# A change to a kernel

A Trainium2 kernel in raw Bass. Each change is traced through the code before it is run; then its result is given, and at the end why.

## The inputs

The reference program's inputs, by name, type and shape:

~~~text
x: float32 [6250, 128]
src: int32 [100000]
dst: int32 [100000]
edge_attr_16: float32 [100000, 16]
L0_gnn_Wk: float32 [128, 128]
L0_gnn_bk: float32 [128]
L0_gnn_Wq: float32 [128, 128]
L0_gnn_bq: float32 [128]
L0_gnn_Wv: float32 [128, 128]
L0_gnn_bv: float32 [128]
L0_gnn_Wa: float32 [128, 128]
L0_gnn_ba: float32 [128]
L0_gnn_rel_att: float32 [8, 16, 16]
L0_gnn_rel_msg: float32 [8, 16, 16]
L0_gnn_rel_pri: float32 [8]
L0_gnn_skip: float32 [1]
L1_gnn_We: float32 [16, 128]
L1_gnn_be: float32 [128]
L1_gnn_W1: float32 [4, 128, 128]
L1_gnn_b1: float32 [4, 128]
L1_gnn_W2: float32 [4, 128, 128]
L1_gnn_b2: float32 [4, 128]
L1_gnn_gamma: float32 [4, 128]
L1_gnn_beta: float32 [4, 128]
L2_gnn_W1: float32 [128, 128]
L2_gnn_b1: float32 [128]
L2_gnn_W2: float32 [128, 128]
L2_gnn_b2: float32 [128]
L3_gnn_W: float32 [128, 128]
L3_gnn_W_self: float32 [128, 128]
~~~

## The kernel

This version passes the check below. Parts that the changes do not touch are left out, as marked.

~~~python
from contextlib import ExitStack
import itertools
import numpy as np
import concourse.bass as bass
from concourse import mybir
def build_program(nc, t, out):
    f32, i32 = mybir.dt.float32, mybir.dt.int32
    ALU, ACT, AX = mybir.AluOpType, mybir.ActivationFunctionType, mybir.AxisListType
    ds = bass.ds
    P = 128
    N, D = t["x"].shape
    E, ED = t["edge_attr_16"].shape
    LAYERS = t["L1_gnn_W1"].shape[0]
    HEADS, DK = t["L0_gnn_rel_att"].shape[:2]
    J = 4
    CHUNK = J * P
    CHUNKS = -(-E // CHUNK)
    EP = CHUNKS * CHUNK
    WINDOWS = -(-N // P)
    NP = WINDOWS * P
    PAD_DST = NP - 1
    assert PAD_DST >= N
    STEPS = CHUNKS + WINDOWS - 1
    LAST = STEPS
    assert STEPS % 2 == 0 and CHUNKS % 4 == 0 and WINDOWS % 2 == 1
    RING = 7
    GROUP = 7
    assert CHUNKS % RING == 0 and WINDOWS % GROUP == 0
    FLAT = EP // P
    FH = J * HEADS
# ... lines 31 to 34 left out
    CHUNK_, SLOT_, WIN_, GROUP_, END_ = (0, 255), (8, 7), (11, 63), (17, 7), (20, 1)
    UNROLL = 4
    BEFORE = 1
    ROWS = 2 * UNROLL
    assert LAST % UNROLL == 0 and GROUP >= UNROLL
    assert CHUNKS <= 255 and RING <= 7 and WINDOWS < 63 and WINDOWS // GROUP < 8
    assert LAST + ROWS <= 2 * P
    HALVES = ((0, 4), (4, 7))
    assert HALVES[-1][1] == GROUP
    N_ONEHOT = LAST + 2
    N_STEP = LAST + 1
    N_AGG = LAST
    ctx = ExitStack()
    with ctx:
        def sb(name, shape, dt=f32):
            return ctx.enter_context(nc.sbuf_tensor(name, shape, dt))
        def pb(name, shape, dt=f32):
            return ctx.enter_context(nc.psum_tensor(name, shape, dt))
        def sem(name):
            return ctx.enter_context(nc.semaphore(name))
# ... lines 55 to 57 left out
        attr_d = dram("edge_attr_padded", (EP, ED))
# ... lines 59 to 62 left out
        v_d = dram("value_rows_by_edge", (CHUNKS, P, J * D))
        score_d = dram("scores_by_edge", (EP * HEADS,))
        weight_d = dram("weights_by_edge", (EP * HEADS,))
        attr_sorted_d = dram("edge_attr_sorted", (EP, ED))
        gate_d = dram("gates_by_edge", (CHUNKS, P, J * D))
        x_res = sb("x_res", [P, WINDOWS, D])
        h_res = sb("h_res", [P, WINDOWS, D])
        kv_words = RING * J * 2 * D
        sums = sb("sums", [P, max(WINDOWS * AGGW, kv_words)])
        agg = sums[:, 0:WINDOWS * AGGW].rearrange("p (w k) -> p w k", k=AGGW)
        kv_rows = sums[:, 0:kv_words].rearrange("p (s j d) -> p s j d", s=RING, j=J)
        score = sb("score", [P, CHUNKS, FH])
# ... lines 75 to 77 left out
        rows = sb("rows", [P, RING * J * COLS])
        ring = rows[:, 0:RING * CHUNK].rearrange("p (s j d) -> p s j d", s=RING, j=J)
        dst_rows = rows[:, 0:RING * CHUNK].rearrange("p (s e) -> p s e", s=RING)
        vals = rows[:, :].rearrange("p (s j k) -> p s j k", s=RING, j=J)
        gates = q_res[:, :, :].rearrange("p w d -> p (w d)")[:, 0:RING * J * D]\
            .rearrange("p (s j d) -> p s j d", s=RING, j=J)
        assert D == P
        onehots = sb("onehots", [P, 4, J, P])
        onehot, msg = onehots[:, 0:2], onehots[:, 2:4]
        onehot_t = onehot
        gate = sb("gate", [P, 2, J, D])
        group_y = gate[:, :, :, :].rearrange("p u j d -> p (u j) d")[:, 0:GROUP]
# ... lines 90 to 94 left out
        score_words = score[:, :, :].rearrange("p c k -> p (c k)")
        self_u = score_words[:, 0:GROUP_WORDS].rearrange("p (w d) -> p w d", d=D)
        self_t = score_words[:, GROUP_WORDS:2 * GROUP_WORDS]
        node_u = nodes[:, 0:2 * D].rearrange("p (u d) -> p u d", d=D)
        node_t = nodes[:, GROUP_WORDS:GROUP_WORDS + 2 * D].rearrange("p (u d) -> p u d", d=D)
        w_qkv = nodes[:, 2 * D:5 * D].rearrange("p (a d) -> p a d", d=D)
# ... lines 101 to 107 stand in the diff
        dst_ch = sb("dst_ch", [P, CHUNKS * J])
        agg_words = sums[:, :]
        int_flat = agg_words[:, 0:FLAT].bitcast(i32)
        src_flat = agg_words[:, FLAT:3 * FLAT].bitcast(i32).rearrange("p (t i) -> p t i", t=2)
        cmp = agg_words[:, 3 * FLAT:3 * FLAT + CHUNKS]
        dst_words = rows[:, :]
        same_prev = dst_words[:, 0:FLAT]
        same_next = dst_words[:, FLAT:2 * FLAT]
        from_left = dst_words[:, 2 * FLAT:3 * FLAT]
        from_right = dst_words[:, 3 * FLAT:4 * FLAT]
        sort_mine = rows[:, 0:FLAT]
# ... lines 119 to 125 stand in the diff
        edge_nb = sb("edge_nb", [P, 2])
        iota_f = sb("iota_f", [P, P])
        ident = sb("ident", [P, P])
        node_id = sb("node_id", [P, WINDOWS + 1])
        win_base = sb("win_base", [P, WINDOWS + 1])
        iota_chunk = sb("iota_chunk", [P, CHUNKS])
# ... lines 132 to 134 left out
        free_at = sb("free_at", [1, CHUNKS], i32)
# ... lines 136 to 155 left out
        zero_col = sb("zero_col", [P, 1])
        silu_of_zero = sb("silu_of_zero", [P, 2])
        root_all = sb("root_all", [P, 2, WINDOWS])
        rden = sb("rden", [P, GROUP, HEADS])
        kv_out = gate[:, :, 0:2, :].rearrange("p u j d -> p u (j d)")
# ... lines 161 to 169 left out
        w_edge = sb("w_edge", [P, J, D])
# ... lines 171 to 176 left out
        zeros = sb("zeros", [P, (EP - E) * ED // P])
# ... lines 178 to 184 left out
        ps_t = [pb("ps_t0", [P, 512]), pb("ps_t1", [P, 512])]
# ... lines 186 to 244 left out
        products_made = sem("products_made")
        partial_made = sem("partial_made")
        score_added = sem("score_added")
        weighted = sem("weighted")
        ones_set = sem("ones_set")
        segsum_ready = sem("segsum_ready")
# ... lines 251 to 257 stand in the diff
        node_in_ready = sem("node_in_ready")
        node_turned = sem("node_turned")
        node_t_ready = sem("node_t_ready")
        node_mm1_ready = sem("node_mm1_ready")
        node_h_ready = sem("node_h_ready")
# ... lines 263 to 278 left out
        ea_loaded = [sem("ea_loaded0"), sem("ea_loaded1")]
        ea_turned = sem("ea_turned")
        ea_copied = sem("ea_copied")
        waits_alone = {e: sem(f"waits_alone_{e}") for e in ("pe", "act", "dve", "pool", "sp")}
        out_stored = sem("out_stored")
# ... lines 284 to 289 stand in the diff
        def wait_alone(eng, name, semaphore, value):
            eng.wait_ge(semaphore, value).then_inc(waits_alone[name], 1)
        def one_before(value, count):
            return nc.s_assert_within(value - 1, 0, count - 2, skip_runtime_bounds_check_because="it is inside an If of value != 0")
        class Chain:
            def __init__(self, eng, semaphore, base=0):
                self.eng, self.sem, self.base, self.n = eng, semaphore, base, 0
            def __call__(self, ins, alone=False):
                ins.then_inc(self.sem, 1)
                self.n += 1
                if alone:
                    wait_alone(self.eng, "dve", self.sem, self.base + self.n)
                else:
                    self.eng.wait_ge(self.sem, self.base + self.n)
        load_no = itertools.count()
        class StepRow:
            def __init__(self, rows, at):
                self.rows, self.at = rows, at
            def get(self, field, most, step=0):
                shift, mask = field
                value = (self.rows[self.at + step] >> shift) & mask
# ... lines 311 to 326 stand in the diff
                    if behind is not None and n + 1 in behind:
                        turn_ = StepRow(rows_, UNROLL + BEFORE)
                        with eng.If(turn_.ends(-1 - UNROLL)):
                            behind[n + 1](turn_.get(GROUP_, GROUPS - 1, -1 - UNROLL))
                if after is not None:
# ... lines 332 to 337 stand in the diff
            body(0, 0, 0)
            body(1, 1, 0)
            with engine_loop(eng, 1, WINDOWS // 2) as i:
                body(i * 2, 0, i)
                body(i * 2 + 1, 1, i)
            body(WINDOWS - 1, 0, WINDOWS // 2)
        def each_chunk(eng, slots, body):
            for r in range(slots):
                body(r, r, 0)
            with engine_loop(eng, 1, CHUNKS // slots - 1) as g:
                for r in range(slots):
                    body(g * slots + r, r, g)
            for r in range(slots):
                body(CHUNKS - slots + r, r, CHUNKS // slots - 1)
        def is_first(s):
            return isinstance(s, int) and s == 0
        def if_unsorted(eng, name):
            eng.wait_ge(order_known, 1)
            flag = eng.alloc_register(f"{name}_unsorted")
            eng.load([flag], unsorted[0:1, 0:1])
            return eng.If(eng.snap(flag, min_val=0, max_val=EP) != 0)
# ... lines 359 to 361 left out
        def loads_once():
# ... lines 363 to 376 left out
            for h in range(HEADS):
                for n, name in enumerate(("L0_gnn_rel_att", "L0_gnn_rel_msg")):
                    L.append((rel[DK * h:DK * h + DK, n, DK * h:DK * h + DK], t[name][h]))
            for j in range(J):
                L.append((w_edge[ED * j:ED * j + ED, j, :], t["L1_gnn_We"]))
                L.append((w_edge[J * ED:J * ED + 1, j, :],
# ... lines 383 to 387 left out
        def _(sp):
# ... lines 389 to 429 left out
            sp.dma_start(dst_ch[:, :].rearrange("p (c j) -> p c j", j=J),
                         dst_d.rearrange("(c p j) -> p c j", p=P, j=J)).then_inc(dst_ch_loaded, 16)
# ... lines 432 to 435 left out
            sp.dma_start(tab_d[1].rearrange("(p w) d -> p (w d)", p=P),
                         score[:, :, :].rearrange("p c k -> p (c k)")[:, 0:WINDOWS * D]).then_inc(table_cleared, 16)
            def store_kv(w, u, turn):
# ... lines 439 to 444 left out
            idx_by_chunk = src_d.rearrange("t (c p j) -> t c p j", p=P, j=J)
            dst_by_chunk = dst_d.rearrange("(c a i) -> c a i", a=1, i=CHUNK)
            by_chunk = lambda d: d.rearrange("(c p k) -> p c k", p=P, k=FH)
            flat = lambda d: d.rearrange("(p i) -> p i", p=P)
            def store_scores(turn):
                sp.dma_start(by_chunk(score_d)[:, ds(turn * RING, RING), :], score[:, ds(turn * RING, RING), :])\
                    .then_inc(scores_stored, 16)
            def chunk_pass(k, kind, read_sem, read_base, table=0, also=None):
                slots = RING
                ahead = slots - 2
                gathers = kind != "values"
                before = 0 if kind == "scores" else (k - 1) * (CHUNKS // slots)
                gates_before = (k - L1_PASS) * (CHUNKS // slots)
                def load_idx(c, r):
                    sp.dma_start(idx[:, r, :], idx_by_chunk[ds(table, 1), ds(c, 1)].rearrange("t c p j -> p (t c j)"))\
                        .then_inc(idx_loaded[r], 16)
                def give(c, r):
                    if gathers:
                        sp.sem_inc(slot_free, 1)
                    if kind == "scores":
                        sp.dma_start(dst_rows[:, r, :], dst_by_chunk[ds(c, 1), 0, :].broadcast_to([P, CHUNK]))\
                            .then_inc(dst_row_landed[r], 16)
                    if kind == "edges":
                        sp.dma_start(gates[:, r, :, :], gate_d[ds(c, 1)].rearrange("c p (j d) -> p (c j) d", d=D))\
# ... lines 469 to 475 left out
                if kind in ("edges", "rows"):
                    wait_alone(sp, "sp", group_stored, (k - 1) * (16 * GROUPS))
                    wait_alone(sp, "sp", segsum_ready, N_STEP * sum_no(k))
                wait_alone(sp, "sp", read_sem, read_base)
                for c in range(ahead):
# ... lines 481 to 483 left out
                if kind == "scores":
                    sp.wait_ge(dst_row_landed[0], 16)
                    sp.sem_inc(dst_row_ready, 1)
                def body(c, r, turn):
                    left = CHUNKS - c if isinstance(c, int) and c >= CHUNKS - slots else CHUNKS
                    if gathers and left > slots - 1:
                        load_idx(c + slots - 1, (r + slots - 1) % slots)
                    if left > ahead:
                        if not (isinstance(c, int) and c < 2):
                            until = sp.value_load(free_at[0:1, ds(c - 2, 1)], min_val=0, max_val=LAST + 1)
                            wait_alone(sp, "sp", read_sem, until + read_base)
                            if kind == "scores":
# ... lines 496 to 501 stand in the diff
                        sp.sem_inc(dst_row_ready, 1)
                    if gathers:
                        wait_alone(sp, "sp", rows_landed[r], (before + turn + 1) * (16 * J))
                    else:
                        sp.wait_ge(values_landed[r], (turn + 1) * 16)
                    if kind == "edges":
                        sp.wait_ge(gates_landed[r], (gates_before + turn + 1) * 16)
                    sp.sem_inc(rows_ready, 1)
                    if kind == "scores":
                        sp.dma_start(v_d[ds(c, 1)].rearrange("c p (j d) -> p (c j) d", d=D),
# ... lines 512 to 518 stand in the diff
            store_scores(CHUNKS // RING - 1)
            sp.wait_ge(scores_stored, 16 * (CHUNKS // RING))
            score_flat = score[:, :, :].rearrange("p c k -> p (c k)")
            sp.dma_start(score_flat, flat(score_d)).then_inc(scores_flat, 16)
            sp.wait_ge(exp_ready, HEADS)
            sp.dma_start(flat(weight_d), scan_a).then_inc(weights_stored, 16)
            sp.wait_ge(weights_stored, 16)
            sp.dma_start(score[:, 0:RING, :], by_chunk(weight_d)[:, 0:RING, :]).then_inc(first_weights_loaded, 16)
            def load_weights():
                sp.dma_start(score[:, RING:CHUNKS, :], by_chunk(weight_d)[:, RING:CHUNKS, :]).then_inc(weights_loaded, 16)
            chunk_pass(1, "values", segsum_ready, 0, also=load_weights)
# ... lines 530 to 536 left out
            with sp.Fori(0, LAYERS) as l:
                k = l + L1_PASS
                chunk_pass(k, "edges", gates_added, l * N_ONEHOT, l & 1, also=lambda: layer_loads(l))
            sp.wait_ge(gates_added, LAYERS * N_ONEHOT)
            for n in range(3):
                k = CONV_PASS + n
                chunk_pass(k, "rows", segsum_ready, N_STEP * sum_no(k), (LAYERS + n) % 2)
            sp.wait_ge(out_stored, 16 * (GROUPS + 1))
        @block.gpsimd
        def _(pool):
# ... lines 547 to 564 left out
            nc.gpsimd.memset(attr_t[:, :, :], 1.0)
            nc.gpsimd.memset(zero_col[:, :], 0.0)
            nc.gpsimd.memset(q_res[:, WINDOWS, :], 0.0)
            nc.gpsimd.memset(score[:, :, :], 0.0)
# ... lines 569 to 572 left out
            with if_unsorted(pool, "pool"):
                pool.sem_inc(batches_moved, 1)
                with pool.Fori(0, FLAT) as i:
                    wait_alone(pool, "pool", sort_ready, i + 1)
                    wait_alone(pool, "pool", sort_attr_loaded, (i + 1) * 16)
                    place = lambda n: bass.IndirectOffsetOnAxis(ap=sort_idx[:, n:n + 1], axis=0)
                    sources = src_d.rearrange("t (e a) -> (t e) a", a=1)
                    for n in range(2):
                        pool.indirect_dma_start(sources, place(n), sort_src[:, n:n + 1], None).then_inc(sources_moved, 16)
                    pool.indirect_dma_start(dst_d.rearrange("(e a) -> e a", a=1), place(0), sort_dst, None)\
# ... lines 583 to 586 left out
                    pool.sem_inc(batches_moved, 1)
            def gather_pass(k, table):
                first = isinstance(k, int) and k == 0
                target = kv_rows if first else ring
                before = 0 if first else (k - 1) * (CHUNKS // RING)
                def body(c, r, turn):
                    pool.wait_ge(idx_loaded[r], (before + turn + 1) * 16)
                    wait_alone(pool, "pool", slot_free, before * RING + c + 1)
                    for j in range(J):
                        pool.indirect_dma_start(
                            target[:, r, j, :], None, table,
                            bass.IndirectOffsetOnAxis(ap=idx[:, r, j:j + 1], axis=0)).then_inc(rows_landed[r], 16)
                each_chunk(pool, RING, body)
            def keep_h(w, u, turn):
# ... lines 601 to 606 left out
            def weigh(c, r, turn):
                wait_alone(pool, "pool", values_landed[r], (turn + 1) * 16)
                nc.gpsimd.tensor_copy(vals[:, r, :, D:D + HEADS],
                                      score[:, ds(c, 1), :].rearrange("p c (j h) -> p (c j) h", h=HEADS))
                nc.gpsimd.tensor_tensor(
                    out=vals[:, r, :, 0:D].rearrange("p j (h d) -> p j h d", d=DK),
                    in0=vals[:, r, :, 0:D].rearrange("p j (h d) -> p j h d", d=DK),
                    in1=score[:, ds(c, 1), :].rearrange("p c (j h a) -> p (c j) h a", h=HEADS, a=1)
                        .to_broadcast([P, J, HEADS, DK]),
                    op=ALU.mult).then_inc(weighted, 1)
                if isinstance(c, int) and c == RING - 1:
# ... lines 618 to 626 left out
        def _(pe):
            pe.sem_inc(node_turned, 1)
# ... lines 629 to 643 left out
            nc.tensor.transpose(ps_t[0][:, 0:P], w_in[:, 0, :], ident[:, :])
            nc.tensor.transpose(ps_t[0][:, P:2 * P], w_in[:, 1, :], ident[:, :]).then_inc(w_turned, 1)
# ... lines 646 to 651 left out
            def project(w, u):
                pe.wait_ge(h0t_ready, w + 1)
                if not (isinstance(w, int) and w < 2):
# ... lines 655 to 657 left out
            def turn_h0(w, u, turn):
                pe.wait_ge(h0_ready, w + 1)
                if not (isinstance(w, int) and w < 2):
                    pe.wait_ge(h0t_ready, w - 1)
                nc.tensor.transpose(ps_t[u][:, 0:P], node_u[:, u, :], ident[:, :]).then_inc(h0_turned, 1)
                if not is_first(w):
# ... lines 664 to 667 left out
            def spread_q(s, u, turn, row):
                pe.wait_ge(onehot_ready, s + 1)
                if is_first(s):
                    pe.wait_ge(qkv_kept, WINDOWS)
                else:
                    pe.wait_ge(products_made, s - 1)
                for j in range(J):
                    last = nc.tensor.matmul(ps_big[u][:, j * D:j * D + D], onehot_t[:, u, j, :],
# ... lines 676 to 691 stand in the diff
            last.then_inc(ends_turned, 1)
            pe.wait_ge(carry_row, 1)
            for n in range(2):
                last = nc.tensor.transpose(ps_mm[1][:, n * HEADS:(n + 1) * HEADS], chain_c[:, n, :], ident[0:HEADS, 0:HEADS])
            last.then_inc(ends_turned, 1)
            def sum_segments(k, s, u, row, width, rhs, ready, ready_at):
# ... lines 698 to 701 left out
                if not is_first(s):
# ... lines 703 to 705 left out
                for j in range(J):
                    last = nc.tensor.matmul(ps_seg[u % 2][:, 0:width], onehots[:, u, j, :], rhs(j), start=j == 0, stop=j == J - 1)
# ... lines 708 to 715 left out
            def sum_products(n, g, halves, products, ready):
                wait_alone(pe, "pe", node_finished, n * GROUPS + g + 1)
                for h, (a, b) in enumerate(HALVES):
                    ready(h)
                    for i in range(a, b):
                        pairs = products(i)
                        for m, (left, right) in enumerate(pairs):
                            last = nc.tensor.matmul(ps_mm[h][:, (i - a) * D:(i - a + 1) * D], left, right,
# ... lines 724 to 726 left out
            halves_u = [(h, group_u, ps_t[n]) for n, h in enumerate(HALVES)]
# ... lines 728 to 733 left out
            def attend(s, u, turn, row):
                slot = row.get(SLOT_, RING - 1)
                sum_segments(1, s, u, row, COLS, lambda j: vals[:, ds(slot, 1), j, :].rearrange("p s k -> p (s k)"),
                             (weighted,), (row.get(CHUNK_, CHUNKS - 1) + 1,))
            pe.wait_ge(ones_set, 1)
            each_step(pe, "pe", attend, buffers=4, behind={1: attend_turn, 2: attend_sum})
            attend_turn(GROUPS - 1)
            attend_sum(GROUPS - 1)
            with pe.Fori(0, LAYERS) as l:
# ... lines 743 to 746 left out
                def layer_hidden(g):
                    wait_alone(pe, "pe", layer_weights, (l + 1) * 96)
                    for h, (a, b) in enumerate(HALVES):
                        wait_alone(pe, "pe", node_t_ready, (n * GROUPS + g) * 2 + (h + 2))
                        nc.tensor.matmul(ps_t[h][:, 0:(b - a) * P], w1[:, :], group_t[:, a * P:b * P],
# ... lines 752 to 755 left out
                def add_gates(s, c, slot, u):
                    wait_alone(pe, "pe", rows_ready, c + k * CHUNKS + 1)
                    wait_alone(pe, "pe", msg_ready, s + l * N_STEP - (0 if is_first(s) else 1))
# ... lines 759 to 764 left out
                def edge_layer(s, u, turn, row):
                    add_gates(s + 1, row.get(CHUNK_, CHUNKS - 1, 1), row.get(SLOT_, RING - 1, 1), 1 - u)
                    sum_segments(k, s, u, row, D, lambda j: msg[:, u, j, 0:D], (msg_ready,), (l * N_STEP + s + 1,))
                each_step(pe, "pe", edge_layer, behind={1: layer_turn, 2: layer_hidden, 3: layer_sum})
                for part in (layer_turn, layer_hidden, layer_sum):
                    part(GROUPS - 1)
            for i_conv in range(3):
# ... lines 772 to 783 left out
                def convolve(s, u, turn, row):
                    slot = row.get(SLOT_, RING - 1)
                    sum_segments(k, s, u, row, D, lambda j: ring[:, ds(slot, 1), j, :].rearrange("p s d -> p (s d)"),
                                 (rows_ready,), (row.get(CHUNK_, CHUNKS - 1) + (k * CHUNKS + 1),))
                each_step(pe, "pe", convolve, behind={1: conv_turn, 2: conv_sum})
# ... lines 789 to 791 left out
        def _(act):
            act.sem_inc(node_t_ready, 1)
# ... lines 794 to 801 left out
            def norm_relu(w, u, turn):
                if not (isinstance(w, int) and w < 2):
# ... lines 804 to 807 left out
            def copy_h0t(w, u):
                act.wait_ge(h0_turned, w + 1)
                if not (isinstance(w, int) and w < 2):
                    act.wait_ge(qkv_ready, w - 1)
                nc.scalar.copy(node_t[:, u, :], ps_t[u][:, 0:P]).then_inc(h0t_ready, 1)
            def turn_h0(w, u, turn):
                norm_relu(w, u, turn)
                if not is_first(w):
                    copy_h0t(w - 1, 1 - u)
            each_window(act, turn_h0)
            copy_h0t(WINDOWS - 1, 0)
# ... lines 819 to 853 stand in the diff
                              h_res[:, ds(g * GROUP, GROUP), :]).then_inc(group_stored, 16)
                nc.scalar.copy(agg[:, ds(g * GROUP, GROUP), 0:D], zero_col[:, :].rearrange("p (a b) -> p a b", a=1)
                               .to_broadcast([P, GROUP, D])).then_inc(agg_cleared, 1)
            def store_out(g):
                act.wait_ge(group_done, sum_no(LIN_PASS) * GROUPS + g + 1)
                if isinstance(g, int) and g == GROUPS - 1:
# ... lines 860 to 866 left out
            copies_u = [(group_t, ps_t[n], h) for n, h in enumerate(HALVES)]
            copies_self = [(self_t, ps_big[n], h) for n, h in enumerate(HALVES)]
            def copy_group(n, g, copies):
                for m, (to, bank, (a, b)) in enumerate(copies):
                    act.wait_ge(node_turned, (n * GROUPS + g) * 2 + (g * (len(copies) - 2) + (m + 2)))
                    nc.scalar.copy(to[:, a * P:b * P], bank[:, 0:(b - a) * P]).then_inc(node_t_ready, 1)
            with engine_loop(act, 0, GROUPS - 1) as g:
                copy_group(0, g, copies_u)
# ... lines 875 to 881 stand in the diff
                        act.wait_ge(node_mm1_ready, (l * GROUPS + g) * 2 + (h + 1))
                        nc.scalar.activation(group_h[:, a * P:b * P], ps_t[h][:, 0:(b - a) * P], ACT.Silu,
                                             bias=b1_col[:, 0:1]).then_inc(node_h_ready, 1)
                def layer_store(g):
                    hidden(g)
                    with act.If(g != 0):
                        store_group(l + 1, one_before(g, GROUPS), (l + 1) & 1)
                def relu(s, u, turn, row):
                    wait_alone(act, "act", segsum_ready, s + (l + 1) * N_STEP - (0 if is_first(s) else 1))
# ... lines 891 to 893 left out
                each_step(act, "act", relu, behind={2: lambda g: copy_group(l + 1, g, copies_u), 3: layer_store})
# ... lines 895 to 898 left out
            for i in range(3):
# ... lines 900 to 905 left out
                with engine_loop(act, 0, GROUPS - 1) as g:
# ... lines 907 to 911 left out
        def _(dve):
            V = nc.vector
            dve.sem_inc(node_finished, 1)
# ... lines 915 to 944 left out
            chain(V.tensor_reduce(sort_small[:, 0:1], sort_run, AX.X, ALU.add))
            dve.sem_inc(order_counted, 1)
            dve.wait_ge(order_summed, 1)
            V.tensor_copy(unsorted[:, :], ps_mm[1][0:1, 0:1]).then_inc(order_known, 1)
            with if_unsorted(dve, "dve"):
                node, below, ahead = sort_small[:, 1:2], sort_small[:, 2:3], sort_small[:, 3:4]
# ... lines 951 to 954 left out
                dve.sem_inc(sort_tri_made, 1)
                OPS_NODE, OPS_MOVE, began = 7, 4, own.n
                with dve.Fori(0, NP) as i:
                    own = Chain(dve, sort_chain, i * OPS_NODE + began)
                    own(V.tensor_scalar(sort_mine, dst_flat[:, :], node, None, ALU.is_equal), alone=True)
                    own(V.tensor_tensor_scan(sort_run, sort_mine, zero_col[:, :].to_broadcast([P, FLAT]), 0.0,
                                             ALU.add, ALU.add), alone=True)
                    dve.sem_inc(sort_counted, 1)
                    wait_alone(dve, "dve", sort_summed, i + 1)
                    own(V.tensor_tensor(ahead, below, ps_mm[1][:, 0:1], ALU.add), alone=True)
                    own(V.tensor_tensor(below, below, ps_mm[1][:, 1:2], ALU.add), alone=True)
                    own(V.scalar_tensor_tensor(sort_run, sort_run, ahead, sort_mine, ALU.add, ALU.mult), alone=True)
                    own(V.tensor_tensor(sort_pos, sort_pos, sort_run, ALU.add), alone=True)
                    own(V.tensor_scalar(node, node, 1.0, None, ALU.add), alone=True)
                    assert own.n == OPS_NODE
                with dve.Fori(0, FLAT) as i:
                    wait_alone(dve, "dve", batches_moved, i + 1)
                    own = Chain(dve, sort_chain, i * OPS_MOVE + (began + NP * OPS_NODE))
                    own(V.tensor_copy(sort_src[:, 0:2], src_flat[:, :, ds(i, 1)].rearrange("p t i -> p (t i)")), alone=True)
                    own(V.tensor_copy(sort_dst, dst_flat[:, ds(i, 1)]), alone=True)
                    own(V.tensor_copy(sort_idx[:, 0:1], sort_pos[:, ds(i, 1)]), alone=True)
                    own(V.tensor_scalar(sort_idx[:, 1:2], sort_pos[:, ds(i, 1)], float(EP), None, ALU.add), alone=True)
                    assert own.n == OPS_MOVE
                    dve.sem_inc(sort_ready, 1)
# ... lines 979 to 983 left out
            V.tensor_scalar(free_at[:, :], last_step[:, :], 1.0, None, ALU.add).then_inc(lasts_made, 1)
            for v, off in enumerate((0, 1, 1 - UNROLL)):
                chain(V.tensor_scalar(sid[:, v, :], step_id[:, :], float(off - BEFORE), None, ALU.add))
# ... lines 987 to 994 left out
            def divide(x, by, quotient, remainder):
                assert all((n * (65536 // by + 1)) >> 16 == n // by for n in range(256))
# ... lines 997 to 1012 left out
            dve.sem_inc(table_made, 1)
            dve.wait_ge(params_loaded, 16 * len(loads_once()))
            chain(V.tensor_scalar(pri[:, :], pri[:, :], float(DK) ** -0.5, None, ALU.mult))
            by_head = lambda a: a.rearrange("p (h d) -> p h d", d=DK)
            spread = lambda a: a.rearrange("p (h a) -> p h a", a=1).to_broadcast([P, HEADS, DK])
# ... lines 1018 to 1022 left out
            V.tensor_copy(w_in_t[:, :, :].rearrange("p a d -> p (a d)"), ps_t[0][:, 0:2 * P]).then_inc(w_copied, 1)
# ... lines 1024 to 1029 left out
            def keep_qkv(w, u, turn):
                dve.wait_ge(qkv_ready, w + 1)
                if not (isinstance(turn, int) and turn == 0):
                    dve.wait_ge(kv_stored[u], turn * 16)
# ... lines 1034 to 1038 left out
            dve.wait_ge(steps_loaded, 16)
            dve.wait_ge(dst_ch_loaded, 16)
            dst_of = lambda c: dst_ch[:, ds(c * J, J)]
            def mark_nodes(s, u, c, slot, w):
                dve.wait_ge(dst_row_ready, c + 1)
                V.tensor_scalar(onehot_t[:, u, :, :].rearrange("p j e -> p e j"),
# ... lines 1045 to 1050 stand in the diff
                           row.get(WIN_, WINDOWS, 1))
                c, slot = row.get(CHUNK_, CHUNKS - 1), row.get(SLOT_, RING - 1)
                dve.wait_ge(q_spread, s + 1)
                dve.wait_ge(rows_ready, c + 1)
                if not is_first(s):
                    dve.wait_ge(partial_made, s)
# ... lines 1057 to 1071 stand in the diff
            chain(V.tensor_tensor(same_prev[:, 0:1], dst_flat[:, 0:1], edge_nb[:, 0:1], ALU.is_equal))
            chain(V.tensor_copy(same_next[:, 0:FLAT - 1], same_prev[:, 1:FLAT]))
            chain(V.tensor_tensor(same_next[:, FLAT - 1:FLAT], dst_flat[:, FLAT - 1:FLAT], edge_nb[:, 1:2], ALU.is_equal))
            chain(V.tensor_scalar(same_prev[:, :], same_prev[:, :], -1.0, -FLOOR, ALU.add, ALU.mult))
            chain(V.tensor_scalar(same_next[:, :], same_next[:, :], -1.0, -FLOOR, ALU.add, ALU.mult))
            chain(V.tensor_tensor_scan(from_left, same_prev, same_prev, 0.0, ALU.min, ALU.min))
# ... lines 1078 to 1082 left out
            score_e = by_edge(score[:, :, :].rearrange("p c k -> p (c k)"))
# ... lines 1084 to 1102 left out
            dve.wait_ge(ends_turned, 2)
            chain(V.tensor_copy(carry[:, :, :].rearrange("p n h -> p (n h)"), ps_mm[1][:, 0:2 * HEADS]))
            for h in range(HEADS):
                chain(V.scalar_tensor_tensor(b_e[:, :, h], from_left, carry[:, 0, h:h + 1], b_e[:, :, h], ALU.add, ALU.max))
                chain(V.scalar_tensor_tensor(b_e[:, :, h], from_right, carry[:, 1, h:h + 1], b_e[:, :, h], ALU.add, ALU.max))
                V.tensor_tensor(a_e[:, :, h], score_e[:, :, h], b_e[:, :, h], ALU.subtract).then_inc(shifted, 1)
# ... lines 1109 to 1115 stand in the diff
                                             b_out[:, :].rearrange("p (a d) -> p a d", a=1).to_broadcast([P, GROUP, D]),
                                             ALU.mult, ALU.add))
                chain(V.tensor_tensor(x_res[:, seven, :], x_res[:, seven, :], group_y[:, :, :], ALU.add))
            def mark_edges(k, s, u, c, w):
                V.scalar_tensor_tensor(onehots[:, u, :, :],
                                       iota_f[:, :].rearrange("p (a n) -> p a n", a=1).to_broadcast([P, J, P]),
                                       win_base[:, ds(w, 1)],
                                       dst_of(c).rearrange("p (j a) -> p j a", a=1).to_broadcast([P, J, P]),
                                       ALU.add, ALU.is_equal).then_inc(onehot_ready, 1)
            def begin_pass(k):
                dve.wait_ge(segsum_ready, sum_no(k) * N_STEP)
                if not (isinstance(k, int) and k == 1):
                    wait_alone(dve, "dve", agg_cleared, sum_no(k) * GROUPS)
                mark_edges(k, 0, 0, 0, 0)
            def mark_next(k, s, u, row):
                dve.wait_ge(segsum_ready, sum_no(k) * N_STEP + s)
                mark_edges(k, s + 1, 1 - u, row.get(CHUNK_, CHUNKS - 1, 1), row.get(WIN_, WINDOWS, 1))
            def add_previous(k, s, u, row, width):
                dve.wait_ge(agg_added, s - 1 + sum_no(k) * N_AGG)
                mine = win(agg, row.get(WIN_, WINDOWS - 1, -1), width)
                V.tensor_tensor(mine, mine, ps_seg[(u + 1) % 2][:, 0:width], ALU.add).then_inc(agg_added, 1)
            def update_groups(k, start, finish, halves=2):
# ... lines 1138 to 1141 left out
                def after(s, row):
                    with dve.If(row.ends(-1 - UNROLL)):
                        end_group(row.get(GROUP_, GROUPS - 1, -1 - UNROLL))
                    with dve.If(row.ends(-1)):
                        g = row.get(GROUP_, GROUPS - 1, -1)
# ... lines 1147 to 1149 left out
                return after, lambda: end_group(GROUPS - 1)
            def of_half(a, g, h):
                first, end = HALVES[h]
                return a[:, ds(g * GROUP + first, end - first), :]
            def summed(h):
                first, end = HALVES[h]
                return ps_mm[h][:, 0:(end - first) * D].rearrange("p (w d) -> p w d", d=D)
# ... lines 1157 to 1181 left out
            def start_attention(g):
# ... lines 1183 to 1185 left out
                V.tensor_tensor(group_u.rearrange("p w (h d) -> p w h d", d=DK),
                                grp(agg, g).rearrange("p w (h d) -> p w h d", d=DK),
                                rden[:, :, :].rearrange("p w (h a) -> p w h a", a=1).to_broadcast([P, GROUP, HEADS, DK]),
                                ALU.mult).then_inc(node_in_ready, 1)
            def finish_attention(g):
# ... lines 1191 to 1195 left out
                dve.sem_inc(node_finished, 1)
                normalise(do, x_res, g)
                V.tensor_scalar(grp(h_res, g), group_y[:, :, :], 0.0, None, ALU.max).then_inc(group_done, 1)
                assert do.n == OPS_ATT
            begin_pass(1)
            def mark_ahead(s, u, row, n):
                mark_edges(1, s + n, (u + n) % 4, row.get(CHUNK_, CHUNKS - 1, n), row.get(WIN_, WINDOWS, n))
            def attend(s, u, turn, row):
                if is_first(s):
                    mark_ahead(s, u, row, 1)
                mark_ahead(s, u, row, 2)
                if not is_first(s):
                    dve.wait_ge(segsum_ready, s)
                    add_previous(1, s, u, row, AGGW)
            after, end_last = update_groups(1, start_attention, finish_attention)
            each_step(dve, "dve", attend, after, buffers=4)
# ... lines 1212 to 1214 left out
            with dve.Fori(0, LAYERS) as l:
# ... lines 1216 to 1218 left out
                def finish_layer(g):
# ... lines 1220 to 1224 left out
                    dve.sem_inc(node_finished, 1)
# ... lines 1226 to 1235 left out
                    assert do.n == OPS_LAYER
                    with dve.If(l == LAYERS - 1):
# ... lines 1238 to 1242 left out
                        assert own.n == OPS_RESIDUAL
                    dve.sem_inc(group_done, 1)
                begin_pass(k)
                def edge_layer(s, u, turn, row):
                    mark_next(k, s, u, row)
                    if not is_first(s):
                        add_previous(k, s, u, row, D)
                after, end_last = update_groups(k, start_layer, finish_layer)
                each_step(dve, "dve", edge_layer, after)
                end_last()
            OPS_CONV = (2, 3 + OPS_NORM, 0)
            for i in range(3):
# ... lines 1255 to 1261 left out
                def finish_conv(g):
                    do = Chain(dve, group_chain[2 + i], g * OPS_CONV[i])
                    if i == 2:
# ... lines 1265 to 1267 left out
                        dve.sem_inc(group_done, 1)
                    else:
                        for h, (first, end) in enumerate(HALVES):
                            over = dinv[:, ds(g * GROUP + first, end - first)].rearrange("p (w a) -> p w a", a=1)\
                                .to_broadcast([P, end - first, D])
                            last = V.tensor_tensor(of_half(h_res, g, h), summed(h), over, ALU.mult)
                        do(last, alone=True)
                        dve.sem_inc(node_finished, 1)
# ... lines 1276 to 1284 left out
                    assert do.n == OPS_CONV[i]
                begin_pass(k)
                def convolve(s, u, turn, row):
                    mark_next(k, s, u, row)
                    if not is_first(s):
                        add_previous(k, s, u, row, D)
                after, end_last = update_groups(k, start_conv, finish_conv, 2 if i < 2 else 4)
                each_step(dve, "dve", convolve, after)
# ... lines 1293 to 1311 left out
~~~

## The check

Each version is built for the chip and then run in the instruction-level simulator with its race detector on. The run must end, and the outputs must be finite and agree with the reference within bounds. A version can fail by a data race, a semaphore race, a deadlock, NaN or inf, wrong values, a read of memory that it has not written, or a refusal by the build. The simulator fills memory that was never written with NaN and refuses most reads of bytes that still belong to an earlier tile.

## Change 1, to the kernel above

~~~diff
--- before.py
+++ after.py
@@ -101,7 +101,7 @@
         b_qkv = nodes[:, GROUP_WORDS + 2 * D:GROUP_WORDS + 5 * D].rearrange("p (a d) -> p a d", d=D)
         dst_flat = nodes[:, 2 * GROUP_WORDS:2 * GROUP_WORDS + FLAT]
         prod = msg[:, 0, :, 0:D]
-        part = sb("part", [P, FH])
+        part = sb("part", [P, 2, FH])
         attr_t = sb("attr_t", [P, 2, P])
         idx = sb("idx", [P, RING, J], i32)
         ea_in = sb("ea_in", [P, 2, J * ED])
@@ -119,7 +119,7 @@
         sort_run = rows[:, FLAT:2 * FLAT]
         sort_pos = rows[:, 2 * FLAT:3 * FLAT]
         sort_tri = msg[:, 0, 0, 0:P]
-        sort_src, sort_idx, sort_dst = idx[:, 1, :], idx[:, 0, :], part[:, 0:1]
+        sort_src, sort_idx, sort_dst = idx[:, 1, :], idx[:, 0, :], part[:, 0, 0:1]
         sort_attr = ea_in[:, 0, 0:ED]
         sort_small = sb("sort_small", [P, 4])
         unsorted = sb("unsorted", [1, 1], i32)
@@ -251,7 +251,7 @@
         agg_added = sem("agg_added")
         edge_projected = sem("edge_projected")
         gate_ready = sem("gate_ready")
-        gate_stored = sem("gate_stored")
+        gate_stored = [sem("gate_stored0"), sem("gate_stored1")]
         agg_cleared = sem("agg_cleared")
         gates_added = sem("gates_added")
         msg_ready = sem("msg_ready")
@@ -284,6 +284,8 @@
         L1_PASS = 2
         CONV_PASS = L1_PASS + LAYERS
         LIN_PASS = CONV_PASS + 2
+        GATE_TURNS = CHUNKS // UNROLL
+        assert CHUNKS % UNROLL == 0 and UNROLL % 2 == 0 and GATE_TURNS < LAST // UNROLL
         sum_no = lambda k: k - 1
         onehot_no = lambda k, s: k * N_ONEHOT + s + (1 if isinstance(k, int) and k <= 1 else 2)
         GROUPS = WINDOWS // GROUP
@@ -311,16 +313,12 @@
                 return nc.s_assert_within(value, 0, most, skip_runtime_bounds_check_because="the table holds no more")
             def ends(self, step):
                 return (self.rows[self.at + step] >> END_[0]) != 0
-        def each_step(eng, name, body, after=None, buffers=2, behind=None):
+        def each_step(eng, name, body, after=None, buffers=2, behind=None, turns=(0, LAST // UNROLL)):
             def load_rows(first):
                 regs = [eng.alloc_register(f"{name}_row{i}_{next(load_no)}") for i in range(ROWS)]
                 eng.load(regs, steps[0:1, ds(first, ROWS)])
                 return [eng.snap(r, donate=True) for r in regs], regs
-            rows_, regs = load_rows(0)
-            body(0, 0, 0, StepRow(rows_, BEFORE))
-            for r in regs:
-                eng.free_register(r)
-            with engine_loop(eng, 0, LAST // UNROLL) as i:
+            def make_turn(i):
                 rows_, regs = load_rows(i * UNROLL)
                 for n in range(UNROLL):
                     body(i * UNROLL + (n + 1), (n + 1) % buffers, i * (UNROLL // 2) + (n + 1) // 2, StepRow(rows_, n + 1 + BEFORE))
@@ -332,6 +330,17 @@
                     after(i * UNROLL + UNROLL, StepRow(rows_, UNROLL + BEFORE))
                 for r in regs:
                     eng.free_register(r)
+            begin, end = turns
+            if begin == 0:
+                rows_, regs = load_rows(0)
+                body(0, 0, 0, StepRow(rows_, BEFORE))
+                for r in regs:
+                    eng.free_register(r)
+            if end - begin == 1:
+                make_turn(begin)
+            else:
+                with engine_loop(eng, begin, end) as i:
+                    make_turn(i)
         def engine_loop(eng, first, end):
             return eng.Fori(first, end)
         def each_window(eng, body):
@@ -496,6 +505,9 @@
                                 sp.wait_ge(spilled[(r + ahead) % slots], (turn + (1 if r >= 2 else 0)) * 16)
                         give(c + ahead, (r + ahead) % slots)
                     if kind == "scores" and r == 1 and not (isinstance(turn, int) and turn == 0):
+                        if left <= ahead:
+                            until = sp.value_load(free_at[0:1, ds(c - 2, 1)], min_val=0, max_val=LAST + 1)
+                        wait_alone(sp, "sp", score_added, until)
                         store_scores(turn - 1)
                     if kind == "scores" and left > 1:
                         sp.wait_ge(dst_row_landed[(r + 1) % slots], (turn + (2 if r == slots - 1 else 1)) * 16)
@@ -512,7 +524,7 @@
                                      kv_rows[:, r, :, D:2 * D]).then_inc(spilled[r], 16)
                 each_chunk(sp, slots, body)
             sp.wait_ge(table_cleared, 16)
-            chunk_pass(0, "scores", score_added, 0)
+            chunk_pass(0, "scores", products_made, 0)
             for r in range(RING):
                 sp.wait_ge(spilled[r], 16 * (CHUNKS // RING))
             sp.wait_ge(score_added, N_STEP)
@@ -676,16 +688,22 @@
                                             q_res[:, ds(row.get(WIN_, WINDOWS), 1), :].rearrange("p w d -> p (w d)"),
                                             start=True, stop=True)
                 last.then_inc(q_spread, 1)
+            def spread_with_gates(s, u, turn, row):
+                spread_q(s, u, turn, row)
                 if not is_first(s):
                     wait_alone(pe, "pe", ea_copied, s)
                     pe.wait_ge(gate_ready, s - 1)
                     nc.tensor.matmul(ps_mm[1 - u][:, :], attr_t[0:J * ED + 1, 1 - u, :],
                                      w_edge[0:J * ED + 1, :, :].rearrange("p j d -> p (j d)"),
                                      start=True, stop=True).then_inc(edge_projected, 1)
+                if isinstance(s, int) and s == CHUNKS:
+                    return
                 wait_alone(pe, "pe", ea_loaded[u], (turn + 1) * 16)
                 nc.tensor.transpose(ps_t[u][0:J * ED, 0:P], ea_in[:, u, :], ident[:, :]).then_inc(ea_turned, 1)
-            each_step(pe, "pe", spread_q)
-            pe.wait_ge(gate_ready, LAST + 1)
+            each_step(pe, "pe", spread_with_gates, turns=(0, GATE_TURNS - 1))
+            each_step(pe, "pe", spread_with_gates, turns=(GATE_TURNS - 1, GATE_TURNS))
+            each_step(pe, "pe", spread_q, turns=(GATE_TURNS, LAST // UNROLL))
+            pe.wait_ge(gate_ready, CHUNKS + 1)
             pe.wait_ge(ends_ready, 1)
             for n in range(4):
                 last = nc.tensor.transpose(ps_mm[0][0:HEADS, n * P:(n + 1) * P], ends[:, n, :], ident[:, :])
@@ -819,35 +837,44 @@
             act.wait_ge(attr_padded, 32)
             act.wait_ge(steps_loaded, 16)
             act.sem_inc(gate_ready, 1)
+            for b in range(2):
+                act.sem_inc(gate_stored[b], 16)
             attr_by_chunk = attr_d.rearrange("(c p j) k -> c p (j k)", p=P, j=J)
             def load_attr(chunk, u):
                 act.dma_start(ea_in[:, u, :], attr_by_chunk[ds(chunk, 1)].rearrange("c p k -> p (c k)"))\
                     .then_inc(ea_loaded[u], 16)
-            def make_gates(s, u, turn, row):
+            def make_gates(s, u, turn):
                 if is_first(s):
                     load_attr(0, 0)
-                    load_attr(row.get(CHUNK_, CHUNKS - 1, 1), 1)
-                if not is_first(s):
+                    load_attr(1, 1)
+                else:
                     wait_alone(act, "act", edge_projected, s)
+                    wait_alone(act, "act", gate_stored[1 - u], (turn + u) * 16)
                     nc.scalar.activation(gate[:, 1 - u, :, :].rearrange("p j d -> p (j d)"), ps_mm[1 - u][:, :], ACT.Silu)\
                         .then_inc(gate_ready, 1)
-                act.wait_ge(ea_turned, s + 1)
-                nc.scalar.copy(attr_t[0:J * ED, u, :], ps_t[u][0:J * ED, 0:P]).then_inc(ea_copied, 1)
-                load_attr(row.get(CHUNK_, CHUNKS - 1, 2), u)
+                left = CHUNKS - s if isinstance(s, int) else CHUNKS
+                if left > 0:
+                    act.wait_ge(ea_turned, s + 1)
+                    nc.scalar.copy(attr_t[0:J * ED, u, :], ps_t[u][0:J * ED, 0:P]).then_inc(ea_copied, 1)
+                if left > 2:
+                    load_attr(s + 2, u)
                 if not is_first(s):
                     act.wait_ge(gate_ready, s + 1)
-                    wait_alone(act, "act", gate_stored, s * 16 - 16)
-                    act.dma_start(gate_d[ds(row.get(CHUNK_, CHUNKS - 1, -1), 1)].rearrange("c p k -> p (c k)"),
-                                  gate[:, 1 - u, :, :].rearrange("p j d -> p (j d)")).then_inc(gate_stored, 16)
+                    act.dma_start(gate_d[ds(s - 1, 1)].rearrange("c p k -> p (c k)"),
+                                  gate[:, 1 - u, :, :].rearrange("p j d -> p (j d)")).then_inc(gate_stored[1 - u], 16)
             nc.scalar.activation(silu_of_zero[:, 0:1], zero_col[:, :], ACT.Silu)
-            each_step(act, "act", make_gates)
+            make_gates(0, 0, 0)
+            with engine_loop(act, 0, GATE_TURNS - 1) as i:
+                for n in range(1, UNROLL + 1):
+                    make_gates(i * UNROLL + n, n % 2, i * (UNROLL // 2) + n // 2)
+            for s in range(CHUNKS - UNROLL + 1, CHUNKS + 1):
+                make_gates(s, s % 2, s // 2)
             weight_e = scan_a.rearrange("p (i h) -> p i h", h=HEADS)
             for h in range(HEADS):
                 act.wait_ge(shifted, h + 1)
                 nc.scalar.activation(weight_e[:, :, h], weight_e[:, :, h], ACT.Exp).then_inc(exp_ready, 1)
-            act.wait_ge(gate_stored, LAST * 16)
-            act.wait_ge(ea_loaded[0], 16 * (LAST // 2 + 2))
-            act.wait_ge(ea_loaded[1], 16 * (LAST // 2 + 1))
+            for b in range(2):
+                act.wait_ge(gate_stored[b], (CHUNKS // 2 + 1) * 16)
             def store_group(n, g, table):
                 wait_alone(act, "act", group_done, n * GROUPS + g + 1)
                 act.dma_start(tab_d[ds(table, 1), ds(g * (GROUP * P), GROUP * P), :].rearrange("t (w p) d -> p (t w) d", p=P),
@@ -875,7 +902,6 @@
                 store_group(0, g, 0)
             copy_group(0, GROUPS - 1, copies_u)
             store_group(0, GROUPS - 1, 0)
-            nc.scalar.activation(silu_of_zero[:, 1:2], zero_col[:, :], ACT.Silu)
             with act.Fori(0, LAYERS) as l:
                 def hidden(g):
                     for h, (a, b) in enumerate(HALVES):
@@ -1045,6 +1071,12 @@
                                 dst_rows[:, ds(slot, 1), :].rearrange("p s (e j) -> p (s e) j", j=J),
                                 node_id[:, ds(w, 1)], None, ALU.is_equal).then_inc(onehot_ready, 1)
             mark_nodes(0, 0, 0, 0, 0)
+            def add_scores(count, u, c):
+                dve.wait_ge(partial_made, count)
+                if not (isinstance(count, int) and count == 1):
+                    dve.wait_ge(score_added, count - 1)
+                mine = score[:, ds(c, 1), :].rearrange("p c k -> p (c k)")
+                V.tensor_tensor(mine, mine, part[:, u, :], ALU.add).then_inc(score_added, 1)
             def score_step(s, u, turn, row):
                 dve.wait_ge(q_spread, s + 1 - 1)
                 mark_nodes(s + 1, 1 - u, row.get(CHUNK_, CHUNKS - 1, 1), row.get(SLOT_, RING - 1, 1),
@@ -1057,15 +1089,13 @@
                 V.tensor_tensor(prod, ps_big[u][:, :].rearrange("p (j d) -> p j d", d=D),
                                 kv_rows[:, ds(slot, 1), :, 0:D].rearrange("p s j d -> p (s j) d"), ALU.mult)\
                     .then_inc(products_made, 1)
+                if not is_first(s):
+                    add_scores(s, 1 - u, row.get(CHUNK_, CHUNKS - 1, -1))
                 dve.wait_ge(products_made, s + 1)
-                if not is_first(s):
-                    dve.wait_ge(score_added, s)
-                V.tensor_reduce(part[:, :].rearrange("p (j h) -> p j h", j=J), prod.rearrange("p j (h d) -> p j h d", d=DK), AX.X, ALU.add)\
+                V.tensor_reduce(part[:, u, :].rearrange("p (j h) -> p j h", j=J), prod.rearrange("p j (h d) -> p j h d", d=DK), AX.X, ALU.add)\
                     .then_inc(partial_made, 1)
-                dve.wait_ge(partial_made, s + 1)
-                mine = score[:, ds(c, 1), :].rearrange("p c k -> p (c k)")
-                V.tensor_tensor(mine, mine, part[:, :], ALU.add).then_inc(score_added, 1)
             each_step(dve, "dve", score_step)
+            add_scores(N_STEP, LAST % 2, CHUNKS - 1)
             dve.wait_ge(score_added, N_STEP)
             dve.wait_ge(nb_loaded, 32)
             chain(V.tensor_tensor(same_prev[:, 1:FLAT], dst_flat[:, 1:FLAT], dst_flat[:, 0:FLAT - 1], ALU.is_equal))
@@ -1109,7 +1139,8 @@
             dve.wait_ge(shifted, HEADS)
             chain(V.memset(agg[:, :, :], 0.0))
             dve.wait_ge(h0_kept, WINDOWS)
-            dve.wait_ge(gate_stored, LAST * 16)
+            for b in range(2):
+                dve.wait_ge(gate_stored[b], (CHUNKS // 2 + 1) * 16)
             for g in range(GROUPS):
                 seven = slice(g * GROUP, (g + 1) * GROUP)
                 chain(V.scalar_tensor_tensor(group_y[:, :, :], h_res[:, seven, :], alpha[:, 1:2],
~~~

### Trace

1. The hunks in order.
 - `part` grows from `[P, FH]` to `[P, 2, FH]`, and `sort_dst` becomes `part[:, 0, 0:1]`.
 - `gate_stored` becomes two semaphores, and `GATE_TURNS = CHUNKS // UNROLL` is added with asserts.
 - `each_step` takes a range of turns, with its body moved into `make_turn`.
 - SP's scores pass frees slots on `products_made`, and `store_scores` waits on `score_added`.
 - PE makes gates only for steps 0..CHUNKS, and its steps are split over three `each_step` calls. This touches `ps_mm`, `ps_t`, `attr_t` and `ea_in`.
 - ACT's `make_gates` goes by chunk instead of step row. The tail waits change and one dummy Silu is removed.
 - DVE delays the score add by one step (`add_scores`).
 - DVE's late wait covers both gate semaphores.

2. `part`: the slice `part[:, 0, 0:1]` is still `[P, 1]`, as the indirect scatter and `tensor_copy` need. Growth is FH words per partition. One more semaphore is used; the total stands partly in lines left out.

3. `each_step` ranges. PE calls (0, G-1), (G-1, G), (G, LAST//4), with G = GATE_TURNS.
 - The first runs step 0, then steps 1..CHUNKS-4.
 - The second has `end - begin == 1`, so `make_turn(begin)` gets a Python int and steps CHUNKS-3..CHUNKS are ints.
 - The third runs CHUNKS+1..LAST. No step is doubled or lost.
 - Does `s == CHUNKS` ever arrive as a loop value, missing the `return`? Only the middle call reaches it, with an int.
 - `begin == 0` guards step 0, registers are freed in each turn, and the names come from `load_no`.

4. ACT's loop. `make_gates(0,0,0)`, then i = 0..G-2 gives s = 4i+n up to CHUNKS-4, then ints CHUNKS-3..CHUNKS. `turn = 2i + n//2` equals s//2.
 - Loads: chunks 0 and 1, then s+2 at step s while `left > 2`, so the last is CHUNKS-1 at s = CHUNKS-3. In the loop the largest index is CHUNKS-2, in bounds.
 - Each load of chunk s+2 into `ea_in[u]` follows `act.wait_ge(ea_turned, s + 1)`, so the transpose has read the old bytes. PE waits `ea_loaded[u] >= (turn + 1) * 16` at step s; the load of chunk s is number s//2+1 on that semaphore. The next load on it is issued only after that transpose, so two never share it in flight.

5. Gate counts at the end. At s = CHUNKS, PE waits `ea_copied >= CHUNKS`; ACT copies at s = 0..CHUNKS-1, which is CHUNKS copies. PE then makes `edge_projected` equal CHUNKS; ACT at s = CHUNKS waits for exactly that. `gate_ready` ends at 1+CHUNKS, matching `pe.wait_ge(gate_ready, CHUNKS + 1)`. `ps_mm[0]` is therefore evacuated before the `ends` transposes.
 `ps_mm[1-u]` reuse: `gate_ready >= s-1` covers the activation of step s-2. `ps_t[u]` reuse: the `ea_copied >= s` wait stands before the transpose of step s.

6. `gate_stored` values. Each starts with `sem_inc(…, 16)`.
 - s=1: u=1, turn=0, waits [0]>=16, met by the initial increment; the store lifts it to 32.
 - s=2: u=0, turn=1, [1]>=16.
 - s=3: u=1, turn=1, [0]>=32, the store of s=1, which read the same `gate[0]`.
 - s=4: [1]>=32.
 - The final count is CHUNKS/2 stores plus the initial one, as both final waits say.
 Can partial DMA increments satisfy a wait early? The activation of each buffer waits for the full previous count before its next store is issued, so only one DMA is in flight per semaphore. The Trainium skill does advise that a DMA semaphore be 0 at its first DMA use; here it is 16. That is a residual doubt, though every count here is consistent with the offset and the initial increment is waited for before the first DMA.

7. Consumers of `gate_d` and `gate`. The removed `ea_loaded` tail waits covered surplus loads that no longer exist: PE waits for every remaining load. ACT and DVE both wait on the two final counts, so `group_y`, which overlays `gate`, is written after the stores read it. SP's edge pass follows `group_stored`, posted by DMAs that ACT issues after its gate waits.

8. DVE's `score_step`. s=0: product, reduce into `part[0]`, no add. s=1: `partial_made >= 1`, product, `add_scores(1, 0, chunk of step 0)`, reduce into `part[1]`. s=2: `add_scores(2, 1, …)` waits `partial_made >= 2` and `score_added >= 1`, then the reduce overwrites `part[0]`, whose reader was add number 1. That wait closes the write-after-read. In general, the add at s waits for `score_added >= s-1`, exactly the adds of steps 0..s-2, and consecutive adds to one chunk are ordered too.
 - `prod` is overwritten only after `partial_made >= s`; the reduce waits `products_made >= s + 1`.
 - Tail: `add_scores(N_STEP, LAST % 2, CHUNKS - 1)`. LAST is a multiple of 4, so buffer 0, and the last body used (3+1)%2 = 0. The step after the real ones carries chunk CHUNKS-1 only if the table says so; that line is left out. `q_res[:, WINDOWS, :]` is zeroed, which suits a padding step that adds zero. Offset -1 into the row is legal, since BEFORE = 1.

9. SP's slot freeing. Body c refills slot (c+5)%7, the slot of chunk c-2, after `products_made >= free_at[c-2]`, last step + 1. Are `dst_rows` reads finished by then? Marking precedes `onehot_ready`, which precedes `q_spread`, which precedes the product. `kv_rows` is read by the product itself, and the spill DMA has its `spilled` wait. The delayed add reads neither.

10. `store_scores(turn - 1)` at r=1: c = 7·turn+1, so c-2 = 7·turn-1 is the last chunk of the stored ring, and `score_added >= until` covers its last add. In the last ring left = 6 > 5, so `until` is defined in that body; the reload branch is never taken. The final ring follows `score_added >= N_STEP`.

11. Could that wait deadlock, as the add of step S now needs step S+1? With S the last step of chunk c-2, step S+1 belongs to chunk c-1 and needs `rows_ready >= c`; body c-1 has given it. `mark_nodes(S+2)` needs at most chunk c, so `dst_row_ready >= c+1`; body c-1 gave that too (initial 1 plus one per body). PE's extra gate work waits on ACT, whose chain depends on PE and its own DMAs only. No cycle.

12. The removed Silu wrote `silu_of_zero[:, 1:2]`, with no printed reader. The Trainium skill says a compiler pass puts table loads before activations that need them, so only timing moves.

13. Weighing: no fault was reached. The riskiest new access is the reduce into `part[u]` against the delayed add; `dve.wait_ge(score_added, count - 1)` closes it. Next is the score store, closed by `wait_alone(sp, "sp", score_added, until)`. Residual risk lies in the nonzero start of `gate_stored` and the unseen step table. The forecast is a pass.

Verdict before the run: it passes the check (chance of passing: 83 in 100).

### Result

The version passed the check. It also gave the right result on a Trainium2 chip.

## Why change 1 passed

A near version deadlocked:

~~~text
DeadlockException: Deadlock detected!
simulate(): machine quiescent with 5 timeline(s) still parked — deadlock:
  Core 0: DVE waits for an instruction of its own.
  The program has branches, so an instruction said to be still to come may never run.
  Core 0: DVE is stuck at I-7675 (EventSemaphore, just before kernel.py:1079): score_added (Sem201) is 0 and must be >= 1. DVE I-7676 (TensorTensor, kernel.py:1079) would add 1, but comes 3 instructions after this wait, on the same engine; 4 more instructions would add to it.
[cut]
~~~

From that version to this one:

~~~diff
--- before.py
+++ after.py
@@ -1090,7 +1090,4 @@
                                 kv_rows[:, ds(slot, 1), :, 0:D].rearrange("p s j d -> p (s j) d"), ALU.mult)\
                     .then_inc(products_made, 1)
-                dve.wait_ge(products_made, s + 1)
-                if not is_first(s):
-                    dve.wait_ge(score_added, s)
                 if not is_first(s):
                     add_scores(s, 1 - u, row.get(CHUNK_, CHUNKS - 1, -1))
~~~

The easiest place to break was the delayed add's own count. Once `add_scores` runs one step late, the add inside `score_step(s)` is number s, so before it `score_added` can reach only s-1. `add_scores` asks for exactly that: `dve.wait_ge(score_added, count - 1)` with `count` = s. At s=1 it asks for 0, at s=2 for 1; the tail asks for N_STEP-1.

The near version kept `dve.wait_ge(score_added, s)` from the undelayed code, ahead of the add. At s=1 it needs 1 from an add that DVE issues later. The message says this: `score_added` "is 0 and must be >= 1", and I-7676 "comes 3 instructions after this wait, on the same engine". Between them likely stand the `partial_made` wait and the `count - 1` wait. The four other adds match the loop body's other three and the tail's one.

The removed `products_made` wait still stands before `V.tensor_reduce`. That reduce overwrites `part[:, u, :]`, whose reader was add s-1, and the `count - 1` wait orders it.

The deciding rule, that a wait cannot be met by a later increment of its own in-order engine, comes from the code and the message. The chip run gave the right result too.

The trace in hindsight. Step 8 decided it: it ran s=0, 1 and 2 and found that the add at s waits for `score_added >= s-1`, "exactly the adds of steps 0..s-2". The near version's leftover wait asked for one more than that. Step 11 closed another new ordering, SP's wait on `score_added`.

The recounts hold: `gate_stored` 16, 16, 32, 32 at s=1 to 4, CHUNKS copies, last load CHUNKS-1, and left = 6 in the last ring.

Step 8 left the padding step's chunk, and step 6 the nonzero start of `gate_stored`, as doubts resting on unseen lines or general advice. The passing simulator run and the right chip result show neither spoiled this kernel on these inputs.

To carry over. When an accumulate is moved one step later in a software pipeline, recount every wait on its semaphore at the first trips: a wait placed before the delayed add on the same engine may ask only for the adds already issued.
